# A change to a kernel

A Trainium2 kernel in raw Bass. Each change is traced through the code before it is run; then its result is given, and at the end why.

## The inputs

From the reference program:

~~~python
kernel_name = 'mk_adaln_d1_jaxref_r4_f7cf9a'
~~~

The reference program's inputs, by name, type and shape:

~~~text
L0_attn_x: float32 [4, 1024, 512]
L0_attn_ln1_g: float32 [512]
L0_attn_ln1_b: float32 [512]
L0_attn_ln2_g: float32 [512]
L0_attn_ln2_b: float32 [512]
L0_attn_tm_w: float32 [512]
L0_attn_tm_u: float32 [512]
L0_attn_tm_mu_r: float32 [512]
L0_attn_tm_mu_k: float32 [512]
L0_attn_tm_mu_v: float32 [512]
L0_attn_tm_Wr: float32 [512, 512]
L0_attn_tm_Wk: float32 [512, 512]
L0_attn_tm_Wv: float32 [512, 512]
L0_attn_tm_Wout: float32 [512, 512]
L0_attn_cm_mu_r: float32 [512]
L0_attn_cm_mu_k: float32 [512]
L0_attn_cm_Wr: float32 [512, 512]
L0_attn_cm_Wk: float32 [512, 512]
L0_attn_cm_Wv: float32 [512, 512]
L0_ffn_Wr: float32 [8, 512]
L0_ffn_Wg: float32 [8, 352, 512]
L0_ffn_Wu: float32 [8, 352, 512]
L0_ffn_Wd: float32 [8, 512, 352]
L0_ffn_Wsg: float32 [704, 512]
L0_ffn_Wsu: float32 [704, 512]
L0_ffn_Wsd: float32 [512, 704]
L0_c: float32 [4, 512]
L0_wmod: float32 [512, 3072]
~~~

## The kernel

This version passes the check below. Parts that the changes do not touch are left out, as marked.

~~~python
import math
from contextlib import ExitStack
import concourse.bass as bass
from concourse import mybir
ALU = mybir.AluOpType
ACT = mybir.ActivationFunctionType
AX = mybir.AxisListType
F32 = mybir.dt.float32
F32R = mybir.dt.float32r
I32 = mybir.dt.int32
P = 128
D = 512
C = D // P
B, T = 4, 1024
N = B * T
NT = N // P
TPB = T // P
EPS = 1e-5
E = 8
# ... lines 20 to 27 left out
NJ = NPAIR + NSINGLE
FU = 15
SPLIT = 19
# ... lines 31 to 36 left out
XS_ROWS = E * REGION + SPARE
GROUPS = [(0, 8), (8, 8), (16, 8), (24, 4), (28, 4)]
GT = max(size for _, size in GROUPS)
# ... lines 40 to 46 left out
        self.sem = sem
        self.at = {name: i + 1 for i, name in enumerate(names)}
    def done(self, n, name):
        return self.sem, n * len(self.at) + self.at[name]
# ... lines 51 to 53 left out
    def done(self, n, name):
        return self.sem_of[name], n + 1
class Tile:
    def __init__(self, pair, offset, count, first=0):
        self.pair, self.offset, self.count, self.first = pair, offset, count, first
# ... lines 59 to 75 left out
assert sum(is_single(j) for j in range(NJ)) == NSINGLE and not is_single(NJ - 1)
EARLY0 = 2 * FU
ROUTED0 = 2 * SPLIT
# ... lines 79 to 168 left out
    done = -lead
# ... lines 170 to 173 left out
        done = max(done, CHANNEL_UP_TO[n])
# ... lines 175 to 212 left out
def build(nc, io, out):
# ... lines 214 to 217 left out
    mod_d = scratch("mod_rows", [B, 6 * D])
# ... lines 219 to 223 left out
    xs_d = scratch("expert_in_rows", [XS_ROWS, D])
    ys_d = scratch("expert_out_rows", [NU * P, D])
    ctx = ExitStack()
    with ctx:
        def sem(name):
            return ctx.enter_context(nc.semaphore(name))
        def pair_of_sems(name):
            return [sem(f"{name}{p}") for p in range(2)]
        def steps(name, *names):
            return Steps(sem(name), *names)
        def flat(ap):
            return ap.rearrange("p a b -> p (a b)")
# ... lines 236 to 243 left out
        row_of_tile = tables.put("row_of_tile", [P, NJ], I32)
# ... lines 245 to 257 left out
        single_from = after_vecs.put("single_from", [P, 1, E])
# ... lines 259 to 277 left out
        first = w1_shelf
# ... lines 279 to 312 left out
        second = Shelf(nc, w1_at)
# ... lines 314 to 332 left out
        second.at = max(second.at, w1_at + 8 * 4 * C * D + 4 * (2 * D + D + 8 * D))
# ... lines 334 to 354 left out
        assert second.at <= route_at
        routing = Shelf(nc, route_at)
        slots = routing.put("slots", [P, 2, NT], I32)
        w1 = routing.put("w1", [P, NT, 1])
        w2 = routing.put("w2", [P, NT, 1])
        route = {name: routing.put("route_" + name, [P, GT, E]) for name in ("iota", "ex", "sc", "oh1", "oh2")}
        slot_f = Shelf(nc, routing.at - 2 * 4 * GT * E).put("slot_f", [P, 2 * NT, 1])
        out_slots = Shelf(nc, routing.at - 4 * GT * E).put("out_slots", [P, 2, NT], I32)
        assert GT * E == 2 * NT
# ... lines 364 to 367 left out
        region = routing.put("region", [P, 1, E])
# ... lines 369 to 371 left out
        assert routing.at <= kept_at
# ... lines 373 to 377 left out
        assert made.at <= sc_at + 4 * 2 * D
# ... lines 379 to 386 left out
        mod3 = third.put("mod3", [P, B, D])
        y_rows = third.put("y_rows", [P, 2, D])
        assert third.at <= w1_at
# ... lines 390 to 392 left out
        assert fourth.at <= route_at
        temp = Shelf(nc, w2_at + 4 * RAW)
        count = {name: temp.put("count_" + name, [P, 1, E]) for name in ("total", "padded", "even", "paired", "single", "pair_end", "single_end")}
# ... lines 396 to 404 left out
        row_f = temp.put("row_f", [P, NJ, 1])
        assert temp.at <= w2_at + 4 * (2 * RAW - D)
# ... lines 407 to 419 left out
        mod_t_in = pair_of_sems("mod_t_in")
        gb_in = sem("gb_in")
        x_in = pair_of_sems("x_in")
        h_out = pair_of_sems("h_out")
        hin_in = pair_of_sems("hin_in")
        x2_out = pair_of_sems("x2_out")
        x2_in = pair_of_sems("x2_in")
        x2r_in = pair_of_sems("x2r_in")
        xr_in = pair_of_sems("xr_in")
        xres_out = pair_of_sems("xres_out")
        h3_out = pair_of_sems("h3_out")
# ... lines 431 to 433 left out
        rs_in = sem("rs_in")
        rs_out = sem("rs_out")
        fb_in = pair_of_sems("fb_in")
# ... lines 437 to 450 stand in the diff
        y1_in = pair_of_sems("y1_in")
        y2_in = pair_of_sems("y2_in")
        final_out = pair_of_sems("final_out")
# ... lines 454 to 490 left out
        tk_pe = steps("tk_pe", "turned", "cv")
# ... lines 492 to 508 left out
        pads_zero = sem("pads_zero")
        dn_pad = sem("dn_pad")
        raw_pad = sem("raw_pad")
        hid_pad = sem("hid_pad")
        route_vec = sem("route_vec")
        route_exp = sem("route_exp")
        route_pe = sem("route_pe")
        route_done = sem("route_done")
# ... lines 517 to 534 left out
        def shared_halves(part, i):
            if part == "gu":
                return flat(gu_in[i][:]), flat(gu_hi[i][:]), flat(gu_lo[i][:])
            return flat(dn_in[i][:]), flat(dn_hi[i][:]), flat(dn_lo[i][:])
# ... lines 539 to 568 left out
        def mod_t_ready(t):
            batch = t.n // TPB
# ... lines 571 to 573 left out
                eng.wait_ge(h_out[p], 16 * (NT // 2))
        MOD_AT = [1, 2, 7, 8, 9, 14]
        MOD_DONE = MOD_AT[-1]
# ... lines 577 to 582 stand in the diff
        def load_raw_gu(sp, i, gu_rows):
            sp.dma_start(raw[i][:, 0:C * GU], gu_rows).then_inc(raw_gu_in[i], 16)
        def load_raw_dn(sp, i, dn_rows):
# ... lines 586 to 590 left out
        def wait_a2(eng):
            eng.wait_ge(*lg_vec.done(NT - 1, "copied"))
            for p in range(2):
                eng.wait_ge(xres_out[p], 16 * (NT // 2))
                eng.wait_ge(h3_out[p], 16 * (NT // 2))
# ... lines 596 to 601 left out
        def _(sp):
# ... lines 603 to 612 left out
            def store_mod(m):
                sp.wait_ge(mod_vec, MOD_AT[m])
                sp.dma_start(mod_d[:, m * D:(m + 1) * D], mod_rows[m]).then_inc(mod_out, 16)
# ... lines 616 to 628 left out
            for b in range(B):
                sp.dma_start(flat(mod1[:, b]), mod_d[b, 0:2 * D].partition_broadcast(P)).then_inc(mod1_in, 16)
# ... lines 631 to 636 left out
            sp.dma_start(u_bc[:], io["u"].partition_broadcast(P)).then_inc(u_in, 16)
# ... lines 638 to 643 left out
            def load_x(t):
                if t.pair is None and t.n < 3:
                    return
                row = sp.snap(t.n * P) if t.pair is not None else t.n * P
                if t.back(2).real():
                    sp.wait_ge(*lnh_vec.done(t.back(2).n, "scaled"))
                sp.dma_start(x_t[:, t.p, :], x_d[bass.ds(row, P), :]).then_inc(x_in[t.p], 16)
            def store_h(t):
                row = sp.snap(t.n * P) if t.pair is not None else t.n * P
                sp.wait_ge(*lnh_vec.done(t.n, "h"))
                sp.dma_start(h_d[bass.ds(row, P), :], h_t[:, t.p, :]).then_inc(h_out[t.p], 16)
            def spare_rows(t):
                if t.only(1):
                    for first in range(E * REGION, XS_ROWS, P):
                        sp.dma_start(xs_d[first:first + P, :], zero_rows[:]).then_inc(zero_out, 16)
            sp.wait_ge(zeroed, 1)
            def load_hin(t):
                row = sp.snap(t.n * P) if t.pair is not None else t.n * P
# ... lines 662 to 664 left out
                sp.dma_start(hin_t[:, t.p, :], h_d[bass.ds(row, P), :]).then_inc(hin_in[t.p], 16)
            def store_x2(t):
                row = sp.snap(t.n * P) if t.pair is not None else t.n * P
                sp.wait_ge(*x2_vec.done(t.n, "x2"))
                sp.dma_start(x2_d[bass.ds(row, P), :], hin_t[:, t.p, :]).then_inc(x2_out[t.p], 16)
            def load_x2(t):
                row = sp.snap(t.n * P) if t.pair is not None else t.n * P
# ... lines 672 to 674 left out
                sp.dma_start(x2_t[:, t.p, :], x2_d[bass.ds(row, P), :]).then_inc(x2_in[t.p], 16)
# ... lines 676 to 680 left out
            def load_shared_gu(i):
                sp.dma_start(flat(gu_in[i][:]), io["sh_gu"][i]).then_inc(sw_in[i], 16)
# ... lines 683 to 695 left out
            def load_gb(batch):
                sp.dma_start(gb_t[:], mod_d[batch, 5 * D:6 * D].partition_broadcast(P)).then_inc(gb_in, 16)
            def load_shared(t):
# ... lines 699 to 703 left out
                if t.pair is None and t.n == 2 * TPB + LAG + 1:
                    sp.wait_ge(*base_vec.done(TPB - 1, "gated"))
                    load_gb(1)
            def later_x2(t):
                if t.pair is not None or t.n >= 2:
                    load_x2(t)
            def load_mod(t):
                if t.n % TPB:
                    return
                batch = t.n // TPB
                if batch >= 2:
                    sp.wait_ge(*ln3_vec.done((batch - 1) * TPB - 1, "h3"))
                sp.dma_start(mod_t[:, batch % 2].rearrange("p a d -> p (a d)"),
                             mod_d[batch, 2 * D:5 * D].partition_broadcast(P)).then_inc(mod_t_in[batch % 2], 16)
# ... lines 718 to 744 left out
            def store_rs(v):
                if not 0 < v.n < 2 * FU or v.p:
# ... lines 747 to 751 left out
            def load_scattered(n):
                if n == 0:
                    sp.wait_ge(route_ones, 2)
                    sp.wait_ge(route_const, 4)
                if n >= 2:
                    sp.wait_ge(sc_out[n % 2], 32 * (n // 2))
                sp.wait_ge(h3_out[n % 2], 16 * (n // 2) + 16)
                sp.dma_start(sc_rows[:, n % 2, :], h3_d[n * P:(n + 1) * P, :]).then_inc(sc_in[n % 2], 16)
            def load_next_scattered(t):
                for n in scattered_at(t.n + 1):
                    load_scattered(n)
# ... lines 763 to 770 left out
            def time_step_and_gate_up(t):
                time_step(t)
                shared_gate_up(t)
# ... lines 774 to 787 stand in the diff
                    sp.wait_ge(sr_in[order % 2], 16 * (order // 2))
                sp.dma_start(base[:, n, :], xres_d[n * P:(n + 1) * P, :]).then_inc(sr_in[order % 2], 16)
            expert_of = {}
            def load_gu(j):
# ... lines 792 to 798 left out
                load_raw_gu(sp, j % 2, io["ex_gu"][bass.ds(expert_of[j], 1)].rearrange("a p c -> (a p) c"))
            def load_dn(j):
                if j >= 2:
                    sp.wait_ge(*rw_lo_vec.done(j - 2, "dn_lo"))
                if j >= NJ:
                    load_raw_dn(sp, j % 2, io["sh_dn"][j - NJ])
# ... lines 805 to 827 stand in the diff
                j, half = UNIT[ROUTED0 + k].load, UNIT[ROUTED0 + k].half
                column = table_column(j)
                first = sp.value_load(row_of_tile[0:1, column:column + 1], min_val=0,
                                      max_val=XS_ROWS - (P if is_single(j) else R))
                if k >= 2:
# ... lines 833 to 840 stand in the diff
                load_rows(k)
            sp.wait_ge(rs_out, 16 * FU)
            def load_base(n):
# ... lines 844 to 846 left out
            def routed_step(unit):
                if unit.k + 3 < NU:
                    load_rows(unit.k + 3)
                if unit.begins and unit.load < FU:
                    load_base(unit.load)
                elif unit.begins and SPLIT <= unit.load < NT:
                    load_residual(unit.load)
                for j, part in LO_BEFORE[unit.u] + LO_AFTER[unit.u]:
                    if j + 2 < NJ + 2:
# ... lines 856 to 861 stand in the diff
                sp.wait_ge(*cb_vec.done(q, "out"))
                sp.dma_start(out_d[2 * q * P:2 * (q + 1) * P, :].rearrange("(a p) d -> p a d", p=P),
                             cb_out[:, q % 2]).then_inc(final_out[q % 2], 16)
# ... lines 865 to 871 left out
        def _(pool):
            pool.memset(ident[:], 0.0).then_inc(const_pool, 1)
            pool.iota(keep_i[:].rearrange("p (t c) -> p t c", c=C), [[0, NT // TPB], [1, TPB], [0, C]], base=0,
# ... lines 875 to 926 left out
            def scatter(n):
                pool.wait_ge(route_vec, (group_of(n) + 1) * ROUTE_OPS)
                pool.wait_ge(sc_in[n % 2], 16 * (n // 2) + 16)
                for k in range(2):
                    pool.indirect_dma_start(xs_d, bass.IndirectOffsetOnAxis(ap=slots[:, k, n:n + 1], axis=0),
# ... lines 932 to 935 left out
            def route_consts(t):
# ... lines 937 to 944 left out
                pool.tensor_copy(region[:, 0, :], region_i[:]).then_inc(route_const, 1)
# ... lines 946 to 972 left out
            pool.memset(y_rows[:, 0, :], 0.0).then_inc(pads_zero, 1)
# ... lines 974 to 979 left out
            def scatter_last(n):
                pool.wait_ge(route_vec, (group_of(n) + 1) * ROUTE_OPS)
# ... lines 982 to 992 left out
            for pair in range(NT // 2):
                for k, (rows, arrived) in enumerate(((cb_y1, y1_in), (cb_y2, y2_in))):
                    if pair >= 2:
                        pool.wait_ge(*(cb_vec.done(pair - 2, "both") if k else cb_act.done(pair - 2, "first")))
                    for a in range(2):
                        n = 2 * pair + a
                        pool.indirect_dma_start(rows[:, pair % 2, a, :], None, ys_d,
                                                bass.IndirectOffsetOnAxis(ap=out_slots[:, k, n:n + 1], axis=0)
                                                ).then_inc(arrived[pair % 2], 16)
        @block.scalar
        def _(act):
            act.wait_ge(c_in, 16)
            act.activation(cT[:], cT[:], ACT.Silu).then_inc(silu_c, 1)
            for i, w in enumerate(ORDER):
# ... lines 1007 to 1009 left out
                act.activation(flat(hi[w][:]), staged[i], ACT.Copy).then_inc(wsplit_hi, 1)
# ... lines 1011 to 1034 left out
            def rwhi(t):
# ... lines 1036 to 1038 left out
                act.activation(flat(rw_hi[:]), PS_TR[:], ACT.Copy).then_inc(rw_act.sem, 1)
# ... lines 1040 to 1060 left out
            def k2_of(t):
                if t.back(1).real():
                    act.wait_ge(*tk_pe.done(t.back(1).n, "turned"))
# ... lines 1064 to 1067 left out
            def k2hi(t):
                if t.back(1).real():
                    act.wait_ge(*tk_pe.done(t.back(1).n, "cv"))
                act.wait_ge(*tk_pe.done(t.n, "turned"))
                act.activation(flat(k2_hi[:]), PS_TK[:], ACT.Copy).then_inc(tk_act.sem, 1)
            def h3hi(t):
# ... lines 1074 to 1077 left out
                act.activation(flat(h3_hl[:, 0]), PS_T23[:], ACT.Copy).then_inc(t3_act.sem, 1)
# ... lines 1079 to 1093 left out
            def hidhi(u, follows=True):
# ... lines 1095 to 1097 left out
                act.activation(flat(hid_hi[:]), PS_H[:, 0:FK * P], ACT.Copy).then_inc(u_act.sem, 1)
# ... lines 1099 to 1110 left out
            def first_turned(t):
                if t.pair is None and t.n == LAG - 1:
# ... lines 1113 to 1117 left out
            def silu_of(v):
# ... lines 1119 to 1124 left out
                if v.n == 2 * FU - 1:
                    load_turned(FU + 1)
                else:
                    fused_turned(v.half + 1)
                if v.n == 2 * FU - 3:
                    act.wait_ge(*xh2_vec.done(NT - 1, "xhat"))
                    load_turned(FU)
# ... lines 1132 to 1136 left out
            def route_exp_of(g):
                if g is not None:
                    ex = route["ex"][:, 0:GROUPS[g][1], :]
                    act.wait_ge(route_vec, g * ROUTE_OPS + ROUTE_LESS_MAX)
                    act.activation(ex, ex, ACT.Exp).then_inc(route_exp, 1)
# ... lines 1142 to 1161 left out
            def routed_x_hi(k):
                if k >= 2:
                    act.wait_ge(*u_pe.done(ROUTED0 + k - 2, "up"))
                else:
                    act.wait_ge(*u_pe.done(max(u for u in UNIT if UNIT[u].early and UNIT[u].x_slot == k), "up"))
                act.wait_ge(*x_pe.done(k, "turned"))
                act.activation(flat(ex_x_hi[k % 2]), PS_X[:], ACT.Copy).then_inc(x_act.sem, 1)
            def expert_hi(j, part):
                if part == "gu":
                    act.wait_ge(*u_pe.done(LAST_OF[j - 2], "up"))
                    act.wait_ge(raw_gu_in[j % 2], 16 * (j // 2) + 16)
                    act.activation(flat(gu_hi[j % 2][:]), raw[j % 2][:, 0:C * GU], ACT.Copy).then_inc(rw_hi_act.sem, 1)
                else:
                    act.wait_ge(*u_pe.done(LAST_OF[j - 2], "down"))
                    act.wait_ge(raw_dn_in[j % 2], 32 * (j // 2) + 32)
                    act.activation(flat(dn_hi[j % 2][:]), raw[j % 2][:, C * GU:RAW], ACT.Copy).then_inc(rw_hi_act.sem, 1)
            def store_y(k):
                j, half = UNIT[ROUTED0 + k].load, UNIT[ROUTED0 + k].half
                column = table_column(j)
                first = NPAIR * R + (column - NPAIR) * P if is_single(j) else column * R + half * P
                act.wait_ge(*y_row_vec.done(k, "y"))
                act.dma_start(ys_d[first:first + P, :], y_rows[:, k % 2, :]).then_inc(ys_out[k % 2], 16)
# ... lines 1184 to 1196 stand in the diff
                unit = UNIT[u]
                for piece in HI_FIRST[u]:
                    expert_hi(*piece)
                if unit.k + 1 < NU:
                    routed_x_hi(unit.k + 1)
# ... lines 1202 to 1205 left out
                if unit.k >= NU - 2:
                    act.wait_ge(*u_pe.done(u, "up"))
                    load_turned(SPLIT + unit.k - (NU - 2))
                if unit.k >= 2:
                    store_y(unit.k - 2)
            def first_product(q):
# ... lines 1212 to 1214 left out
                elif q >= 2:
# ... lines 1216 to 1240 left out
        def _(dve):
            def split_lo(i):
                w = ORDER[i]
                dve.wait_ge(wsplit_hi, i + 1)
                dve.tensor_tensor(flat(lo[w][:]), staged[i], flat(hi[w][:]).bitcast(F32),
                                  ALU.subtract).then_inc(wsplit_lo, 1)
            def mod_row(m):
                dve.wait_ge(mod_mm, m + 1)
                step = MOD_AT[m - 1] if m else 0
                if m in (GA, GB):
                    dve.wait_ge(mod_vec, step)
                    dve.tensor_scalar(gate_sign, psum[m][0:B, :], 0.0, 2.0, ALU.is_ge, ALU.mult).then_inc(mod_vec, 1)
                    dve.tensor_scalar(gate_neg, psum[m][0:B, :], -1.0, 0.25, ALU.mult, ALU.max).then_inc(mod_vec, 1)
                    dve.wait_ge(mod_vec, step + 2)
                    dve.tensor_scalar(gate_sign, gate_sign, -1.0, None, ALU.add).then_inc(mod_vec, 1)
                    dve.tensor_tensor(gate_neg, psum[m][0:B, :], gate_neg, ALU.max).then_inc(mod_vec, 1)
                    dve.wait_ge(mod_vec, step + 4)
                    dve.tensor_tensor(mod_rows[m], gate_sign, gate_neg, ALU.mult).then_inc(mod_vec, 1)
                else:
                    dve.tensor_scalar(mod_rows[m], psum[m][0:B, :], 1.0 if m in (CA, CB) else 0.0, None,
# ... lines 1261 to 1274 left out
            dve.wait_ge(mod1_in, 16 * B)
            def split_staged(t):
                if t.pair is None and t.n == 0:
# ... lines 1278 to 1280 left out
            def split_last(t):
                if t.pair is None and t.n == 0:
# ... lines 1283 to 1295 left out
            def scaled(t):
                batch = t.n // TPB
                dve.wait_ge(*lnx_vec.done(t.n, "moments"))
                dve.scalar_tensor_tensor(xh[:], x_t[:, t.p, :], mv1[:, t.p, 0:1],
                                         mod1[:, bass.ds(batch, 1), 1, :].rearrange("p a d -> p (a d)"), ALU.subtract,
                                         ALU.mult).then_inc(lnh_vec.sem, 1)
            def h_of(t):
                batch = t.n // TPB
                if t.back(2).real():
                    dve.wait_ge(h_out[t.p], 16 * t.half)
                elif t.n == 0:
# ... lines 1307 to 1309 left out
                dve.scalar_tensor_tensor(h_t[:, t.p, :], xh[:], rstd1[:, t.p, :],
                                         mod1[:, bass.ds(batch, 1), 0, :].rearrange("p a d -> p (a d)"), ALU.mult,
# ... lines 1312 to 1324 left out
            def first_col(t):
                if t.back(1).real():
                    dve.wait_ge(*h1T_act.done(t.back(1).n, "h1T"))
                dve.tensor_tensor(h1T[:, t.p, :, 0:1], h1T[:, 1 - t.p, :, P:P + 1],
                                  keep[:, bass.ds(t.n * C, C)].unsqueeze(2), ALU.mult).then_inc(mix_vec.sem, 1)
# ... lines 1330 to 1379 left out
            def first_col_2(t):
                if t.back(1).real():
                    dve.wait_ge(*h2T_act.done(t.back(1).n, "h2T"))
                dve.tensor_tensor(h2T[:, t.p, :, 0:1], h2T[:, 1 - t.p, :, P:P + 1],
                                  keep[:, bass.ds(t.n * C, C)].unsqueeze(2), ALU.mult).then_inc(mix2_vec.sem, 1)
# ... lines 1385 to 1403 left out
            def y_of(t):
                dve.wait_ge(*tk_pe.done(t.n, "cv"))
# ... lines 1406 to 1411 left out
            def gated(t):
                dve.wait_ge(*mod_t_ready(t))
                dve.wait_ge(*res_vec.done(t.n, "x3"))
                dve.tensor_tensor(sr2[:, t.p, :], sr2[:, t.p, :], mod_t[:, t.n // TPB % 2, 0, :], ALU.mult).then_inc(res_vec.sem, 1)
# ... lines 1416 to 1480 left out
            def base_fused(tile, last_unit, follows):
                dve.wait_ge(*u_pe.done(last_unit, "down"))
                dve.wait_ge(gb_in, 16 * (tile // TPB) + 16)
# ... lines 1484 to 1492 left out
            taken = [0]
            def link(instruction):
                taken[0] += 1
                instruction.then_inc(route_vec, 1)
                dve.wait_ge(route_vec, taken[0])
            def less_max(g):
                n0, size = GROUPS[g]
                mx, ex = row["mx"][:, 0:size, :], route["ex"][:, 0:size, :]
                dve.wait_ge(*lg_vec.done(n0 + size - 1, "copied"))
                link(dve.tensor_reduce(mx[:, :, 0], logits[:, n0:n0 + size, :], AX.X, ALU.max))
                link(dve.tensor_tensor(ex, logits[:, n0:n0 + size, :], mx.to_broadcast([P, size, E]), ALU.subtract))
                assert taken[0] == g * ROUTE_OPS + ROUTE_LESS_MAX
            def best(size, w, one_hot):
                scores, tmp, iota = route["sc"][:, 0:size, :], route["ex"][:, 0:size, :], route["iota"][:, 0:size, :]
# ... lines 1507 to 1512 left out
            def softmax_and_first(g):
                n0, size = GROUPS[g]
                ex, total, rec = route["ex"][:, 0:size, :], row["sum"][:, 0:size, :], row["rec"][:, 0:size, :]
                dve.wait_ge(route_exp, g + 1)
                link(dve.tensor_reduce(total[:, :, 0], ex, AX.X, ALU.add))
                link(dve.reciprocal(rec, total))
                link(dve.tensor_tensor(route["sc"][:, 0:size, :], ex, rec.to_broadcast([P, size, E]), ALU.mult))
                dve.wait_ge(route_const, 4)
                best(size, w1[:, n0:n0 + size, :], route["oh1"][:, 0:size, :])
            def second(g):
                n0, size = GROUPS[g]
                scores, oh1, oh2 = (flat(route[name][:, 0:size, :]) for name in ("sc", "oh1", "oh2"))
                link(dve.scalar_tensor_tensor(scores, oh1, -2.0, scores, ALU.mult, ALU.add))
                best(size, w2[:, n0:n0 + size, :], route["oh2"][:, 0:size, :])
                link(dve.tensor_tensor(flat(hot[:, GT - size:GT, :]), oh1, oh2, ALU.add))
                assert taken[0] == g * ROUTE_OPS + ROUTE_HOT
            def row_slots(g):
                n0, size = GROUPS[g]
                pos, tmp, sums = route["sc"][:, 0:size, :], route["ex"][:, 0:size, :], row["s1"][:, 0:size, :]
# ... lines 1532 to 1534 left out
                assert taken[0] == g * ROUTE_OPS + ROUTE_RANK
                for k, name in enumerate(("oh1", "oh2")):
                    link(dve.tensor_tensor(tmp, route[name][:, 0:size, :], pos, ALU.mult))
                    link(dve.tensor_reduce(sums[:, :, 0], tmp, AX.X, ALU.add))
                    link(dve.tensor_copy(slots[:, k, n0:n0 + size], sums[:, :, 0]))
                assert taken[0] == (g + 1) * ROUTE_OPS
# ... lines 1541 to 1561 left out
            steady = [(logits_out, 3), (routing(3, row_slots), None), (routing(0, less_max), None),
                      (x3, 1), (gated, 1), (xres, 1), (mixes_2, -1), (fused_hidlo, LAG), (mix_lo_2, -1), (first_col_2, -2),
                      (stats_3, 1), (moments_3, 1), (xhat_2, -2), (fused_hid, LAG), (k2lo, 0), (h3lo, 2),
                      (routing(1, softmax_and_first), None), (routing(2, second), None),
# ... lines 1566 to 1581 left out
            for i in range(2):
                dve.memset(raw[i][F % P:P, RAW - D:RAW], 0.0).then_inc(raw_pad, 1)
# ... lines 1584 to 1586 left out
            def expert_tables():
                total, padded, even, paired = (count[name] for name in ("total", "padded", "even", "paired"))
                pair_end = count["pair_end"]
                iota = route["iota"][:, 0:1, :]
                link(dve.tensor_tensor(upto[:], iota.to_broadcast([P, E, E]),
# ... lines 1592 to 1597 stand in the diff
                link(dve.tensor_scalar(even_i[:], count_i[:], -R, None, ALU.bitwise_and))
                link(dve.tensor_copy(even[:, 0, :], even_i[:]))
                running(even, pair_end)
                link(dve.tensor_scalar(pair_end[:], pair_end[:], float(NPAIR * R), None, ALU.min))
# ... lines 1602 to 1608 stand in the diff
                running(single, single_end)
                link(dve.tensor_scalar(step_single[:], padded[:], -1.0, float(REGION), ALU.mult, ALU.add))
                link(dve.tensor_tensor(step_single[:, :, 0:E - 1], step_single[:, :, 0:E - 1], paired[:, :, 1:E], ALU.add))
                link(dve.tensor_scalar(step_single[:, :, E - 1:E], step_single[:, :, E - 1:E], float(SPARE_PAIRS * R), None,
                                       ALU.add))
                dve.wait_ge(table_const, 1)
                for ends, steps_of, p0, p1 in ((pair_end, step_pair, 0, NPAIR), (single_end, step_single, NPAIR, NJ)):
                    here = [P, p1 - p0, E]
# ... lines 1617 to 1622 stand in the diff
                link(dve.tensor_reduce(row_f[:, :, 0], steps_below[:], AX.X, ALU.add))
# ... lines 1624 to 1629 stand in the diff
                link(dve.tensor_tensor(single_from[:], region[:], paired[:], ALU.add))
                link(dve.tensor_scalar(begin_single[:], begin_single[:], float(NPAIR * R), None, ALU.add))
                link(dve.tensor_tensor(begin_single[:], begin_single[:], pair_end[:], ALU.subtract))
                link(dve.tensor_tensor(begin_pair[:, :, 1:E], single_end[:, :, 0:E - 1], padded[:, :, 0:E - 1], ALU.subtract))
# ... lines 1634 to 1654 stand in the diff
            def hid_of(u):
                dve.wait_ge(*u_pe.done(u - 2, "turned"))
# ... lines 1657 to 1663 stand in the diff
                order = n - FU
                dve.wait_ge(sr_in[order % 2], 16 * (order // 2) + 16)
                if n >= 2 * COMBINED_FIRST:
# ... lines 1667 to 1669 left out
            def x_lo(k):
                dve.wait_ge(*x_act.done(k, "hi"))
                dve.tensor_tensor(flat(ex_x_lo[k % 2]), PS_X[:], flat(ex_x_hi[k % 2]).bitcast(F32),
                                  ALU.subtract).then_inc(x_vec.sem, 1)
            def expert_lo(j, part):
# ... lines 1675 to 1677 left out
                dve.tensor_tensor(flat(w_lo[j % 2][:]), raw[j % 2][:, cols], flat(w_hi[j % 2][:]).bitcast(F32),
                                  ALU.subtract).then_inc(rw_lo_vec.sem, 1)
            def y_of_unit(k):
                if k >= 2:
                    dve.wait_ge(ys_out[k % 2], 16 * (k // 2))
                dve.wait_ge(*u_pe.done(ROUTED0 + k, "down"))
                dve.tensor_copy(y_rows[:, k % 2, :], PS_Y[:]).then_inc(y_row_vec.sem, 1)
# ... lines 1685 to 1701 stand in the diff
                if unit.k + 1 < NU:
                    x_lo(unit.k + 1)
                hidlo_rows(u - 1)
# ... lines 1705 to 1711 left out
                else:
                    base_of(SPLIT - 1)
            def weighted(q):
# ... lines 1715 to 1722 left out
                batch = q // (TPB // 2)
                dve.tensor_tensor(cb_out[:, p], cb_out[:, p], mod3[:, batch:batch + 1, :].to_broadcast([P, 2, D]),
                                  ALU.mult).then_inc(cb_vec.sem, 1)
            def combined(q):
# ... lines 1727 to 1729 left out
                if q >= COMBINED_FIRST:
                    for n in range(2 * q, 2 * q + 2):
                        order = n - FU
# ... lines 1733 to 1737 left out
            for u in range(LATE0, UNITS):
                unit = UNIT[u]
                pairs = [q for q in range(NT // 2) if combined_at(q) == (unit.n, unit.half)]
                if unit.n == SPLIT + 1 and not unit.half:
                    for k in range(2):
                        dve.wait_ge(fb_in[k], 16 * len(range(k, FU, 2)))
# ... lines 1744 to 1764 left out
        def _(pe):
            pe.wait_ge(silu_c, 1)
            for m in range(6):
                if m % 2 == 0:
                    pe.wait_ge(wmod_in[m // 2], 16 * C)
                for c in range(C):
                    last = pe.matmul(psum[m][0:B, :], cT[:, c, :], wmod[:, c, m * D:(m + 1) * D], start=(c == 0),
# ... lines 1772 to 1783 left out
            def r(t):
                if t.back(1).real():
                    pe.wait_ge(*sr_act.done(t.back(1).n, "sr"))
                if t.pair is None and t.n == 0:
# ... lines 1788 to 1836 left out
            def tk(t):
# ... lines 1838 to 1840 left out
                turn(pe, PS_TK, k2_t).then_inc(tk_pe.sem, 1)
            def cv(t):
# ... lines 1843 to 1847 left out
                product(pe, cv_bank(t.n)[:], chunks_of(k2_hi), chunks_of(k2_lo), chunks_of(hi["v2"]),
                        chunks_of(lo["v2"])).then_inc(tk_pe.sem, 1)
# ... lines 1850 to 1881 left out
            def fused_up(v):
# ... lines 1883 to 1897 left out
                if g is not None:
                    pe.wait_ge(route_vec, g * ROUTE_OPS + ROUTE_RANK)
# ... lines 1900 to 1912 left out
            def rank(g):
                n0, size = GROUPS[g]
                first = GT - size
                pe.wait_ge(route_ones, 2)
                pe.wait_ge(route_vec, g * ROUTE_OPS + ROUTE_HOT)
# ... lines 1918 to 1938 left out
            ramp = [(later_r2, 0), (router, 3), (tk, 1), (later_k2, 0), (t2, -2), (cv, 1), (t3, 2)]
            middle = [(r2, 0), (router, 3), (tk, 1), (k2, 0), (cv, 1), (fused_up, LAG), (tk, 0), (t3, 2), (cv, 0), (router, 2), (t2, -2)]
            steady = [(r2, 0), (k2, 0), (fused_up, LAG), (tk, 0), (t3, 2), (fused_down, LAG), (cv, 0),
                      (rank_in_step, None), (router, 2), (t2, -2)]
            channel_step = by_phase(before, ramp, middle, steady)
            def time_step_with_first(t):
# ... lines 1945 to 1948 left out
                elif t.only(NT + 1):
# ... lines 1950 to 1955 left out
            def up(u):
# ... lines 1957 to 1961 left out
                elif not unit.half:
# ... lines 1963 to 1965 left out
                if u == EARLY0:
                    pe.wait_ge(*lg_vec.done(NT - 1, "copied"))
                    pe.wait_ge(*u_vec.done(2 * FU - 1, "hid"))
                elif u == EARLY0 + 1:
                    pe.wait_ge(*t3_vec.done(NT - 1, "h3_lo"))
                    pe.wait_ge(*y_vec.done(NT - 1, "y"))
                else:
                    pe.wait_ge(*u_vec.done(u - 2, "hid"))
                    if u == EARLY0 + 2:
                        pe.wait_ge(route_vec, (len(GROUPS) - 1) * ROUTE_OPS + ROUTE_RANK)
# ... lines 1976 to 1984 left out
            def down(u):
                unit = UNIT[u]
                if unit.routed:
                    if unit.k:
                        pe.wait_ge(*y_row_vec.done(unit.k - 1, "y"))
                    else:
                        pe.wait_ge(*base_vec.done(SPLIT - 1, "gated"))
                    if unit.begins:
                        pe.wait_ge(*rw_lo_vec.done(unit.load, "dn_lo"))
                elif not unit.half:
# ... lines 1995 to 2002 left out
            def turn_rows(k):
                if k:
                    pe.wait_ge(*x_vec.done(k - 1, "lo"))
                pe.wait_ge(ex_in[k % 2], 16 * (k // 2) + 16)
                turn(pe, PS_X, ex_x[:, k % 2, :]).then_inc(x_pe.sem, 1)
# ... lines 2008 to 2013 stand in the diff
                    fused_last_down(u - 1)
                    continue
                if u == EARLY0 + 1:
# ... lines 2017 to 2024 stand in the diff
    import numpy as np
    import concourse.bacc as bacc
# ... lines 2027 to 2048 left out
    out = nc.dram_tensor("out", (B, T, D), F32, kind="ExternalOutput").ap()
# ... lines 2050 to 2052 left out
~~~

## The check

Each version is built for the chip and then run in the instruction-level simulator with its race detector on. The run must end, and the outputs must be finite and agree with the reference within bounds. A version can fail by a data race, a semaphore race, a deadlock, NaN or inf, wrong values, a read of memory that it has not written, or a refusal by the build. The simulator fills memory that was never written with NaN and refuses most reads of bytes that still belong to an earlier tile.

## Change 1, to the kernel above

~~~diff
--- before.py
+++ after.py
@@ -437,14 +437,14 @@
         zero_out = sem("zero_out")
         raw_gu_in = pair_of_sems("raw_gu_in")
         raw_dn_in = pair_of_sems("raw_dn_in")
-        mod3_in = sem("mod3_in")
+        mod3_in, mod3_late_in = sem("mod3_in"), sem("mod3_late_in")
         sx_in = pair_of_sems("sx_in")
         sr_in = pair_of_sems("sr_in")
         sc_in = pair_of_sems("sc_in")
         sc_out = pair_of_sems("sc_out")
         sc_last_in = pair_of_sems("sc_last_in")
         sc_last_out = sem("sc_last_out")
-        pad_out = sem("pad_out")
+        pad_out = pair_of_sems("pad_out")
         tail_out = sem("tail_out")
         ex_in = pair_of_sems("ex_in")
         ys_out = pair_of_sems("ys_out")
@@ -577,6 +577,9 @@
         CONSTS = 5
         ROUTE_OPS = 25
         ROUTE_LESS_MAX, ROUTE_HOT, ROUTE_RANK = 2, 17, 19
+        EARLY_BATCHES = range(FU // TPB, (SPLIT - 1) // TPB + 1)
+        PAD_ROWS_AT = len(GROUPS) * ROUTE_OPS + 3
+        SHIFTS_AT = PAD_ROWS_AT + 35
         def bridge(dve, which, reached):
             dve.wait_ge(*reached)
             dve.tensor_copy(bridge_col[:, which:which + 1], eps[:])
@@ -774,14 +777,11 @@
             joined(lead, time_lag, time_step_and_gate_up, channel_step_and_rows)
             def load_last_scattered(n):
                 sp.dma_start(last_rows(n), h3_d[n * P:(n + 1) * P, :]).then_inc(sc_last_in[n // 30], 16)
-            wait_a2(sp)
-            for n in range(24, 26):
-                load_scattered(n)
-            for n in range(26, 30):
-                load_last_scattered(n)
-            sp.wait_ge(raw_pad, 2)
-            for b in range(B):
-                sp.dma_start(mod3[:, b, :], mod_d[b, 5 * D:6 * D].partition_broadcast(P)).then_inc(mod3_in, 16)
+            sp.wait_ge(*tk_pe.done(NT - 1, "cv"))
+            def load_mod3(b, arrived):
+                sp.dma_start(mod3[:, b, :], mod_d[b, 5 * D:6 * D].partition_broadcast(P)).then_inc(arrived, 16)
+            for b in EARLY_BATCHES:
+                load_mod3(b, mod3_in)
             def load_residual(n):
                 order = n - FU
                 if order >= 2:
@@ -805,23 +805,35 @@
                 else:
                     load_raw_dn(sp, j % 2, io["ex_dn"][bass.ds(expert_of[j], 1)].rearrange("a f d -> (a f) d"))
             def pad_rows(e):
+                if e >= 2:
+                    sp.wait_ge(pad_out[e % 2], 16 * (e // 2))
                 first = sp.value_load(pad_row[0:1, e:e + 1], min_val=e * REGION, max_val=e * REGION + N)
-                sp.dma_start(xs_d[bass.ds(first, P), :], y_rows[:, 0, :]).then_inc(pad_out, 16)
+                sp.dma_start(xs_d[bass.ds(first, P), :], y_rows[:, 0, :]).then_inc(pad_out[e % 2], 16)
+            wait_a2(sp)
+            for n in range(24, 26):
+                load_scattered(n)
+            for n in range(26, 30):
+                load_last_scattered(n)
             for n in range(FU, FU + 2):
                 load_residual(n)
             sp.wait_ge(*base_vec.done(FU - 1, "base"))
             sp.dma_start(xres_d[(FU - 1) * P:FU * P, :], rs_t[:]).then_inc(rs_out, 16)
-            for n in range(FU + 2, SPLIT):
-                load_residual(n)
+            sp.wait_ge(pads_zero, 1)
+            sp.wait_ge(route_vec, PAD_ROWS_AT)
+            for e in range(E // 2):
+                pad_rows(e)
             for n in range(30, NT):
                 sp.wait_ge(sc_out[n % 2], 32 * 13)
                 load_last_scattered(n)
+            for e in range(E // 2, E):
+                pad_rows(e)
+            sp.wait_ge(raw_pad, 2)
             sp.wait_ge(route_done, 1)
             load_gu(0)
             load_dn(0)
-            sp.wait_ge(pads_zero, 1)
-            for e in range(E):
-                pad_rows(e)
+            for n in range(FU + 2, SPLIT):
+                load_residual(n)
+            sp.wait_ge(route_vec, SHIFTS_AT)
             load_gu(1)
             load_dn(1)
             def load_rows(k):
@@ -833,8 +845,8 @@
                     sp.wait_ge(*x_pe.done(k - 2, "turned"))
                 sp.dma_start(ex_x[:, k % 2, :], xs_d[bass.ds(first + half * P, P), :]).then_inc(ex_in[k % 2], 16)
             sp.wait_ge(h3T_out, 16 * NT)
-            sp.wait_ge(pad_out, 16 * E)
             for p in range(2):
+                sp.wait_ge(pad_out[p], 16 * (E // 2))
                 sp.wait_ge(sc_out[p], 32 * 13)
             sp.wait_ge(sc_last_out, 32 * (NT - 26))
             for k in range(3):
@@ -856,6 +868,9 @@
                         (load_gu if part == "gu" else load_dn)(j + 2)
             load_gu(2)
             load_dn(2)
+            for b in range(B):
+                if b not in EARLY_BATCHES:
+                    load_mod3(b, mod3_late_in)
             for u in range(ROUTED0, LATE0):
                 routed_step(UNIT[u])
             for q in range(COMBINED_FIRST):
@@ -1184,13 +1199,14 @@
             for u in range(EARLY0, ROUTED0):
                 unit = UNIT[u]
                 hidhi(u - 1)
+                if u == ROUTED0 - 1:
+                    routed_x_hi(0)
                 for piece in HI_FIRST[u]:
                     expert_hi(*piece)
                 silu(u, unit.slot)
                 if unit.half and unit.n + 2 < SPLIT:
                     act.wait_ge(*u_pe.done(u, "up"))
                     load_turned(unit.n + 2)
-            routed_x_hi(0)
             act.wait_ge(h3T_out, 16 * NT)
             expert_hi(0, "dn")
             for u in range(ROUTED0, LATE0):
@@ -1592,6 +1608,7 @@
                                        route["iota"][:, 0, :].unsqueeze(2).to_broadcast([P, E, E]), ALU.is_le))
                 link(dve.tensor_tensor(total[:], carry[:], region[:], ALU.subtract))
                 link(dve.tensor_copy(pad_row[:], carry[:, 0, :]))
+                assert taken[0] == PAD_ROWS_AT
                 link(dve.tensor_scalar(count_i[:], total[:, 0, :], float(P - 1), None, ALU.add))
                 link(dve.tensor_scalar(count_i[:], count_i[:], -P, None, ALU.bitwise_and))
                 link(dve.tensor_copy(padded[:, 0, :], count_i[:]))
@@ -1602,7 +1619,7 @@
                 link(dve.tensor_copy(paired[:], pair_end[:]))
                 link(dve.tensor_tensor(paired[:, :, 1:E], pair_end[:, :, 1:E], pair_end[:, :, 0:E - 1], ALU.subtract))
                 link(dve.tensor_scalar(step_pair[:], paired[:], -1.0, float(REGION), ALU.mult, ALU.add))
-            def tile_tables():
+            def tile_ends():
                 padded, paired, single = (count[name] for name in ("padded", "paired", "single"))
                 pair_end, single_end = count["pair_end"], count["single_end"]
                 link(dve.tensor_tensor(single[:], padded[:], paired[:], ALU.subtract))
@@ -1617,6 +1634,8 @@
                     link(dve.tensor_tensor(below[:, p0:p1, :], ends[:].to_broadcast(here), first_row[:, p0:p1, :], ALU.is_le))
                     link(dve.tensor_tensor(steps_below[:, p0:p1, :], below[:, p0:p1, :], steps_of[:].to_broadcast(here),
                                            ALU.mult))
+            def tile_tables():
+                paired = count["paired"]
                 link(dve.tensor_reduce(eid_f[:, :, 0], below[:], AX.X, ALU.add))
                 link(dve.tensor_scalar(eid_f[:], eid_f[:], float(E - 1), None, ALU.min))
                 link(dve.tensor_copy(eid[:], eid_f[:, :, 0]))
@@ -1624,6 +1643,10 @@
                 link(dve.tensor_tensor(row_f[:, :, 0], row_f[:, :, 0], first_row[:, :, 0], ALU.add))
                 link(dve.tensor_tensor(row_f[:, NPAIR:NJ, :], row_f[:, NPAIR:NJ, :],
                                        paired[:, :, 0:1].to_broadcast([P, NSINGLE, 1]), ALU.add))
+                dve.tensor_copy(row_of_tile[:], row_f[:, :, 0]).then_inc(route_done, 1)
+            def slot_shifts():
+                padded, paired, single = (count[name] for name in ("padded", "paired", "single"))
+                pair_end, single_end = count["pair_end"], count["single_end"]
                 begin_pair, begin_single = shift["pair"], shift["single"]
                 link(dve.tensor_tensor(begin_pair[:], pair_end[:], paired[:], ALU.subtract))
                 link(dve.tensor_tensor(begin_single[:], single_end[:], single[:], ALU.subtract))
@@ -1634,21 +1657,26 @@
                 link(dve.tensor_scalar(begin_pair[:, :, 1:E], begin_pair[:, :, 1:E], -1.0, -float(NPAIR * R + REGION),
                                        ALU.mult, ALU.add))
                 link(dve.tensor_tensor(begin_pair[:, :, 1:E], begin_pair[:, :, 1:E], pair_end[:, :, 0:E - 1], ALU.add))
-                dve.tensor_copy(row_of_tile[:], row_f[:, :, 0]).then_inc(route_done, 1)
-            def result_slots():
+                assert taken[0] == SHIFTS_AT, taken[0]
+            every = [P, 2 * NT, E]
+            def slots_past(which):
                 past = y_rows[:, 1, :].rearrange("p (n e) -> p n e", e=E)
-                every = [P, 2 * NT, E]
-                link(dve.tensor_copy(slot_f[:, :, 0], flat(slots[:])))
-                for froms, name, added in ((region, "pair", "sc"), (single_from, "single", "ex")):
+                if which == 0:
+                    link(dve.tensor_copy(slot_f[:, :, 0], flat(slots[:])))
+                for froms, name, added in (((region, "pair", "sc"), (single_from, "single", "ex"))[which],):
                     link(dve.tensor_tensor(past, slot_f[:].to_broadcast(every), froms[:].to_broadcast(every), ALU.is_ge))
                     link(dve.tensor_tensor(past, past, shift[name][:].to_broadcast(every), ALU.mult))
                     link(dve.tensor_reduce(flat(route[added][:]), past, AX.X, ALU.add))
+            def first_slots():
+                slots_past(0)
+            def result_slots():
+                slots_past(1)
                 for added in ("sc", "ex"):
                     link(dve.tensor_tensor(slot_f[:, :, 0], slot_f[:, :, 0], flat(route[added][:]), ALU.add))
                 dve.tensor_copy(flat(out_slots[:]), slot_f[:, :, 0]).then_inc(slots_done, 1)
             LAST = len(GROUPS) - 1
-            BEFORE_HID = {0: (softmax_and_first, second), 2: (expert_tables,), 3: (result_slots,)}
-            AFTER_HID = {1: (row_slots,), 2: (tile_tables,)}
+            BEFORE_HID = {0: (softmax_and_first, second), 2: (expert_tables,), 3: (tile_tables,), 4: (first_slots,)}
+            BEHIND_HID = {1: (row_slots,), 2: (tile_ends,), 3: (slot_shifts,), 4: (result_slots,)}
             def pieces(table, u):
                 for piece in table.get(u - EARLY0, ()):
                     piece(*([LAST] if piece in (softmax_and_first, second, row_slots) else []))
@@ -1657,7 +1685,9 @@
                 hid_rows(u, UNIT[u].slot, UNIT[u].slot)
             def base_of(n):
                 if n == FU:
-                    dve.wait_ge(mod3_in, 16 * B)
+                    dve.wait_ge(mod3_in, 16 * len(EARLY_BATCHES))
+                elif n == SPLIT:
+                    dve.wait_ge(mod3_late_in, 16 * (B - len(EARLY_BATCHES)))
                 dve.wait_ge(*u_pe.done(2 * n + 1 + (0 if n < SPLIT else NU), "down"))
                 dve.wait_ge(*base_vec.done(n - 1, "base"))
                 dve.tensor_tensor(gated_t[:], PS_Y[:], mod3[:, n // TPB, :], ALU.mult).then_inc(base_vec.sem, 1)
@@ -1685,17 +1715,18 @@
             for u in range(EARLY0, ROUTED0):
                 unit = UNIT[u]
                 hidlo_rows(u - 1)
+                if u == ROUTED0 - 1:
+                    x_lo(0)
                 pieces(BEFORE_HID, u)
                 for piece in LO_BEFORE[u]:
                     expert_lo(*piece)
                 hid_of(u)
+                pieces(BEHIND_HID, u)
                 if not unit.half:
                     if unit.n == FU:
                         base_fused(FU - 1, 2 * FU - 1, True)
                     else:
                         base_of(unit.n - 1)
-                pieces(AFTER_HID, u)
-            x_lo(0)
             expert_lo(0, "dn")
             for u in range(ROUTED0, LATE0):
                 unit = UNIT[u]
@@ -2008,6 +2039,8 @@
             for u in range(EARLY0, UNITS):
                 if ROUTED0 <= u < LATE0 - 1:
                     turn_rows(u + 1 - ROUTED0)
+                elif u == ROUTED0 - 1:
+                    turn_rows(0)
                 turn_hid(u - 1)
                 up(u)
                 if u == EARLY0:
@@ -2017,8 +2050,6 @@
                     pe.wait_ge(*u_vec.done(EARLY0, "hid"))
                     rank(len(GROUPS) - 1)
                 down(u - 1)
-                if u == ROUTED0 - 1:
-                    turn_rows(0)
             turn_hid(UNITS - 1)
             down(UNITS - 1)
 def kernel(**inputs):
~~~

### Trace

1. Hunks, in order.
- Semaphores: `mod3_late_in` is added; `pad_out` becomes a pair.
- Constants: `EARLY_BATCHES`, `PAD_ROWS_AT`, `SHIFTS_AT`.
- SP: two `mod3` loads move ahead of `wait_a2(sp)`, behind `tk_pe.done(NT - 1, "cv")`; the raw_pad wait moves down.
- SP: `pad_rows` uses parity semaphores. Four pads precede the loads of tiles 30 and 31, four follow. `load_residual(17)` and `(18)` come after `load_dn(0)`; `load_gu(1)` waits for `SHIFTS_AT`.
- SP: the final pad wait is per parity; late `mod3` loads follow `load_dn(2)`.
- ACT: `routed_x_hi(0)` moves into u = ROUTED0 - 1.
- DVE: the table work is split into `tile_ends`, `tile_tables`, `slot_shifts`, `first_slots` and `result_slots`, with asserts; the pieces behind hid now precede the base work; `x_lo(0)` moves up; `base_of` waits on two semaphores.
- PE: `turn_rows(0)` moves before `turn_hid(36)`.

2. Batches. FU = 15, SPLIT = 19 and TPB = 8 give `range(1, 3)`, batches 1 and 2. `base_of` for n = 15 uses batch 1, and n = 16 to 18 use batch 2. The wait at n = 15 is 32, the sum of both loads, so it is met only when both have landed. The late pair is batches 0 and 3, again 32, waited for at n = 19. Tiles 19 to 23 use batch 2 and 24 to 31 batch 3, after that wait. `weighted(q)` for q = 0 to 3 reads batch 0. Does it run before `base_of(19)`? Late units start at n = 19, and `base_of(19)` belongs to n = 20; the `fb_in` wait for combining also stands at (20, first half). `combined_at` and the order inside that iteration are left out, so this stays an open but small risk.

3. Early `mod3` bytes. The load of batches 1 and 2 now waits only for the last `cv`. `mod3` lies on the `third` shelf, whose start and former owner are left out. The wait names the last reader of `k2_hi`, `k2_lo` and v2, which would fit an overlay of those, but that cannot be confirmed. The source `mod_d` was already being read for `mod1` and `gb_t` much earlier. No printed line shows a conflict.

4. `PAD_ROWS_AT` = 5 * 25 + 3 = 128. `row_slots(LAST)` ends at 125 in u = 31 and `expert_tables` runs at u = 32. Its first links are `upto`, `total` and `pad_row`: 128, as asserted. Every link is waited for by DVE before the next, so intermediate values of `route_vec` have one meaning. SP reads `pad_row` after 128.

5. `SHIFTS_AT` = 163, 35 links after 128. With r links in `running`: `expert_tables` has count_i twice, padded, even_i, even, r, min, paired twice and step_pair, 9 + r. `tile_ends` has single, r, three step_single and four in the loop, 8 + r. `tile_tables` has three for eid and three for row_f, 6. `slot_shifts` has begin_pair, begin_single, single_from, two more begin_single, and three begin_pair, 8. The total is 31 + 2r, so the assert needs r = 2. `running` is left out, but `upto[P, E, E]` fits a multiply and a reduce, two links. The count closes on that form.

6. Raw buffers. `temp` starts at `w2_at + 4 * RAW`, which fits the second raw buffer. `load_gu(1)` overwrites it. The readers of `count`, `padded` and `pair_end` end at link 163, and the last reader of `row_f` increments `route_done`, which SP waits for earlier. `first_slots` and `result_slots` read `slots`, `region`, `single_from`, `shift` and `route`. In the earlier version `load_gu(1)` already followed a `route_done` given before `result_slots`, with nothing ordering it behind the `shift` reads; so passing there implies that `shift` lies elsewhere. `raw_pad` is still waited for before `load_gu(0)`.

7. Pads. e = 0 and 1 issue freely; e = 2 waits for `pad_out[0] >= 16`; e = 7 for `pad_out[1] >= 48`; the end for 64 each. Each semaphore has one DMA in flight. The Trainium skill warns, on DMA completion, against sharing a semaphore between in-flight DMAs; that is respected. `pads_zero` is waited for before the first pad. The first four pads now run beside scatters of tiles 24 and 25. Can they meet? Pads begin at `carry`, the end of the counts for that expert, and scattered rows lie below it. The former pads already ran beside `scatter_last` in the same way. Rows are disjoint. Does a pad still read `y_rows[:, 0]` when y of unit 0 is written? `load_rows(0)` follows both pad waits, and y(0) follows through `ex_in` and PE. Closed. `past` in `y_rows[:, 1]` is read by DVE under links before y(1).

8. SP for a cycle. `load_residual(15)` and `(16)` are issued before the wait on base of tile 14 (DVE at u = 30), so `base_of(15)` at u = 32 and `base_of(16)` at u = 34 do not wait on the pads. `route_vec` 128 comes at u = 32. Loads 30 and 31 need scatters up to 25, whose loads were issued. `pads_zero` stands in Pool's stream before `scatter_last`, so it needs no tile 30. `route_done` comes at u = 33 ahead of the LO pieces. Can ACT wait for `load_gu(0)` before that? `expert_hi(0, "gu")` waits on `LAST_OF[-2]` "up"; the shared weights in that slot seem to serve one half of each early tile, which would put it at u = 36 and the piece near u = 37. `HI_FIRST` is left out; this is the likely placement. `load_residual(17)` then comes before `base_of(17)` at u = 36, and 18 before the routed phase; neither blocks SHIFTS at u = 33.

9. The moved x turn, u = 37. PE: `turn_rows(0)` waits for `ex_in[0]`, issued after `load_dn(1)`, the pads and scatters; those need DVE only to u = 33. Then PE runs `turn_hid(36)` and `up(37)`, where `up` waits for hid(35). ACT: `hidhi(36)`, then `routed_x_hi(0)` waits for the last early "up" in slot 0. If a tile's halves share a slot, that is u = 35, tile 17. Is it a cycle? `up(37)` needs neither `silu(37)` nor `x_lo(0)`; `hid(36)` was made in the previous iteration. So ACT proceeds, then DVE `x_lo(0)`, then hid(37). No cycle.

10. Overwrites by the same move. ACT writes `ex_x_hi[0]` only after that "up", and DVE follows ACT through `x_act.done(0, "hi")`, so the early operand is no longer read. `turn_rows(0)` writes `PS_X` while the `PS_Y` products are live, as `turn_rows(u + 1 - ROUTED0)` does in each routed step, which means separate banks. Former routing use of the bank, if any, is ordered by `route_done` and `ex_in`. `turn_rows(1)` waits for `x_vec.done(0, "lo")`.

11. DVE order. `row_slots` at u = 31 waits for `rank`, which PE issues after hid(30) and before `down(30)`; it does not need hid(31). `tile_ends` before `base_of(15)` only delays it, and SP does not wait for that base to pass 163. `first_slots` at u = 34 writes `route["sc"]`, and `result_slots`, behind hid in the same unit, writes `"ex"`; `past` is reused serially under links. The new locals cover each name: `tile_tables` uses only `paired`, while `slot_shifts` unpacks `padded`, `paired`, `single` and both ends.

12. Weighing. No printed line produces a fault. The riskiest access is the early `mod3` load onto bytes whose former use is left out; its guard is `sp.wait_ge(*tk_pe.done(NT - 1, "cv"))`. Next is `weighted(0)` against the late load. The moved x turn closes on `u_pe.done(max(...), "up")`, and the raw overwrite on `SHIFTS_AT`. If anything fails, a data race on `mod3` is the likeliest, but the forecast is a pass.

Verdict before the run: it passes the check (chance of passing: 77 in 100).

### Result

The version passed the check. It also gave the right result on a Trainium2 chip.

## Why change 1 passed

A near version failed with a semaphore race:

~~~text
SemaphoreRace: SP (I-1089) waits for semaphore $159 pad_out >= 16, which can be met by SP (I-1072) (incremented it to 16) and also by SP (I-1086) (incremented it to 32): on hardware the wait may pass after either.
~~~

From that version to this one (the hunks that bear on the fault; 4 others are left out):

~~~diff
--- before.py
+++ after.py
@@ -445,5 +445,5 @@
         sc_last_in = pair_of_sems("sc_last_in")
         sc_last_out = sem("sc_last_out")
-        pad_out = sem("pad_out")
+        pad_out = pair_of_sems("pad_out")
         tail_out = sem("tail_out")
         ex_in = pair_of_sems("ex_in")
@@ -807,7 +807,7 @@
             def pad_rows(e):
                 if e >= 2:
-                    sp.wait_ge(pad_out, 16 * (e - 1))
+                    sp.wait_ge(pad_out[e % 2], 16 * (e // 2))
                 first = sp.value_load(pad_row[0:1, e:e + 1], min_val=e * REGION, max_val=e * REGION + N)
-                sp.dma_start(xs_d[bass.ds(first, P), :], y_rows[:, 0, :]).then_inc(pad_out, 16)
+                sp.dma_start(xs_d[bass.ds(first, P), :], y_rows[:, 0, :]).then_inc(pad_out[e % 2], 16)
             wait_a2(sp)
             for n in range(24, 26):
@@ -846,6 +846,6 @@
                 sp.dma_start(ex_x[:, k % 2, :], xs_d[bass.ds(first + half * P, P), :]).then_inc(ex_in[k % 2], 16)
             sp.wait_ge(h3T_out, 16 * NT)
-            sp.wait_ge(pad_out, 16 * E)
             for p in range(2):
+                sp.wait_ge(pad_out[p], 16 * (E // 2))
                 sp.wait_ge(sc_out[p], 32 * 13)
             sp.wait_ge(sc_last_out, 32 * (NT - 26))
~~~

The place that could most easily have broken is the pad stores. `pad_rows` now issues DMAs in two groups, with up to two in flight, and each later one waits for an earlier one. In this version the wait is `sp.wait_ge(pad_out[e % 2], 16 * (e // 2))`. For e = 2 it asks `pad_out[0]` for 16, and only pad 0 has been issued on that semaphore; pad 1 counts on `pad_out[1]`. So one increment alone can meet each wait, up to e = 7 with 48 and the final 64 each.

The near version had one semaphore and `sp.wait_ge(pad_out, 16 * (e - 1))`. For e = 2 that asks for 16 while pads 0 and 1 are both in flight. The message names this: `pad_out >= 16` can be met by I-1072 or I-1086, likely pads 0 and 1.

The rule is in the message and in the Trainium skill's DMA page: two DMAs in flight on one semaphore can fill each other's count, so where a wait counts only some of the DMAs in flight, each in-flight slot needs its own.

Change 1 also splits `mod3_in`. On one shared semaphore, a wait for `16 * len(EARLY_BATCHES)` would ask for 32 of a possible 64. The printed hunks do not show which form the near version had, and its message names only `pad_out`.

The trace in hindsight. Step 7 decided it: "Each semaphore has one DMA in flight", recounted as 16 for e = 2, 48 for e = 7, 64 at the end. Step 2 closed the `mod3` split with 32 and 32. Steps 2, 3, 5, 8 and 9 leaned on left-out lines: `combined_at`, the start of `third`, the length of `running`, `HI_FIRST`, `x_slot`. Step 7 compared the pads' overlap with scatters to the former order, which is not a proof. The pass settles that the asserts at 128 and 163 hold, so `running` makes two links, and that the simulator saw no race on `mod3` or the raw buffers in its run. The chip run shows a right result there.

To carry over. When DMA stores are made to overlap behind a running count, list which DMAs may be in flight at each wait, and where the wait counts only some of them, give each in-flight slot its own semaphore so that only one increment can meet the wait.
